# A change to a kernel

A Trainium2 kernel in raw Bass. Each change is traced through the code before it is run; then its result is given, and at the end why.

## The inputs

From the reference program:

~~~python
kernel_name = 'mk_adaln_d2_jaxref_r8_2b6df9'
~~~

The reference program's inputs, by name, type and shape:

~~~text
L0_attn_x: float32 [2, 512, 512]
L0_attn_wq: float32 [512, 4096]
L0_attn_wk: float32 [512, 1024]
L0_attn_wv: float32 [512, 1024]
L0_attn_wo: float32 [4096, 512]
L0_ffn_W: float32 [512, 512]
L0_ffn_bias: float32 [512]
L0_ffn_A: float32 [16, 16, 512]
L0_ffn_Bf: float32 [16, 512, 16]
L0_ffn_coeffs: float32 [16]
L0_ffn_scales: float32 [16]
L0_c: float32 [2, 512]
L0_wmod: float32 [512, 3072]
L1_attn_Wq_down: float32 [512, 64]
L1_attn_Wq_up: float32 [64, 512]
L1_attn_Wq_rope: float32 [512, 8192]
L1_attn_Wkv_down: float32 [512, 64]
L1_attn_Wk_up: float32 [64, 512]
L1_attn_Wv_up: float32 [64, 512]
L1_attn_Wk_rope: float32 [512, 64]
L1_attn_Wo: float32 [512, 512]
L1_ffn_base_W: float32 [512, 512]
L1_ffn_base_b: float32 [512]
L1_ffn_router_W: float32 [15, 512]
L1_ffn_router_b: float32 [15]
L1_ffn_A: float32 [8, 16, 512]
L1_ffn_B: float32 [8, 512, 16]
L1_ffn_expert_map: int32 [15]
L1_c: float32 [2, 512]
L1_wmod: float32 [512, 3072]
~~~

## The kernel

This version passes the check below. Parts that the changes do not touch are left out, as marked.

~~~python
from contextlib import ExitStack
import concourse.bass as bass
from concourse import mybir
F32 = mybir.dt.float32
F32R = mybir.dt.float32r
I32 = mybir.dt.int32
ALU = mybir.AluOpType
ACT = mybir.ActivationFunctionType
AX = mybir.AxisListType
P = 128
B, S, D = 2, 512, 512
KT = D // P
TB = S // P
NT = B * TB
# ... lines 15 to 22 left out
H1, HD1, LAT, ROPE = 128, 4, 64, 64
PAIRS = H1 // 2
UNITS = PAIRS * B
EARLY = B * (KT - 1)
TAIL = UNITS - 10
CR = 4 * HD1
SLOTS = [(0, 0), (0, 1), (1, 0), (1, 1), (0, 2), (0, 3), (1, 2), (1, 3)]
E1, R1 = 8, 16
F_PAD = 256
G_PAD = 1280
W_PAD = 720
NR = 2 * E1 - 1
SCALING = 2.0
def exists(v, n):
    return not isinstance(v, int) or 0 <= v < n
def wait(eng, sem, v):
    if not isinstance(v, int) or v > 0:
        eng.wait_ge(sem, v)
def adaln_two_layers(nc, a, out):
    x_in, out_t = (v.rearrange("b (t p) d -> p (b t) d", p=P) for v in (a["L0_attn_x"], out))
    scratch = lambda name, shape: nc.dram_tensor(name, shape, F32, kind="Internal").ap()
    qc_d = scratch("qc_d", (B, H1, HD1, 2, S))
    kc_d = scratch("kc_d", (B, H1, 2, HD1, S))
    o_d = scratch("o_d", (B, H1, 2, 8, S))
    ctx = ExitStack()
    with ctx:
        def sbuf_in(stack):
            return lambda name, shape, dt=F32: stack.enter_context(nc.sbuf_tensor(name, shape, dt))
        sb = sbuf_in(ctx)
        sem = lambda name: ctx.enter_context(nc.semaphore(name))
        bank = [ctx.enter_context(nc.psum_tensor(f"bank{i}", [P, 512], F32)) for i in range(8)]
        x = sb("x", [P, NT, D])
        hT_hi = sb("hT_hi", [P, KT, B * S], F32R)
        hT_lo = sb("hT_lo", [P, KT, B * S], F32R)
        ident = sb("ident", [P, P])
        cT = sb("cT", [P, 2, B, KT])
        silu_e = sb("silu_e", [P, 2, B, KT])
        silu_d = sb("silu_d", [P, 2, B, KT])
        rowsum = sb("rowsum", [P, 32])
        with ExitStack() as early:
            sbe = sbuf_in(early)
# ... lines 64 to 73 left out
        l0 = ctx.enter_context(ExitStack())
        sb0 = sbuf_in(l0)
# ... lines 76 to 98 left out
        with ExitStack() as pro:
            sbp = sbuf_in(pro)
# ... lines 101 to 114 left out
        l0.close()
        gate = sb("gate", [P, 3, B, D])
        pre = ctx.enter_context(ExitStack())
        sbq = sbuf_in(pre)
        dn = sbq("dn", [P, KT, P])
        kr = sbq("kr", [P, KT, P])
        dn_hi = sbq("dn_hi", [P, KT, P], F32R)
        dn_lo = sbq("dn_lo", [P, KT, P], F32R)
        kr_hi = sbq("kr_hi", [P, KT, P], F32R)
        kr_lo = sbq("kr_lo", [P, KT, P], F32R)
        up = sbq("up", [P, D])
        vup = sbq("vup", [P, D])
# ... lines 127 to 134 stand in the diff
        fw = sbf("fw", [P, KT, D])
        fbf = sbf("fbf", [P, KT, ER0])
        fa = sbf("fa", [P, 2, D])
        fco = sbf("fco", [16, 2])
        fcw = sbf("fcw", [16, 1])
        fer = sbf("fer", [P, 2])
        expand = sbf("expand", [16, ER0])
        sbf("w_pad", [P, W_PAD])
        wm1 = sbf("wm1", [P, 3, KT, D])
        xn1 = sbf("xn1", [P, NT, D])
        full1 = sbf("full1", [P, 4, S])
        fbias = sbf("fbias", [P, D])
# ... lines 147 to 153 left out
        fg = sbf("fg", [P, 2, D])
        f0.close()
        l1 = ctx.enter_context(ExitStack())
        sb1 = sbuf_in(l1)
        sb1("l_pad", [P, F_PAD])
        k2 = sb1("k2", [P, B, 2, S], F32R)
        km = sb1("km", [P, B, 2, S], F32R)
        q2 = sb1("q2", [P, 4, 2, S], F32R)
        vp = sb1("vp", [P, 2, TB, 2, 32])
        mcol = sb1("mcol", [P, 2, 4, 32], F32R)
        wst = sb1("wst", [P, 2, KT, P])
        mrow = sb1("mrow", [P, 2, 4 * 32])
# ... lines 166 to 172 stand in the diff
        l1.close()
        pre.close()
        f1 = ctx.enter_context(ExitStack())
        sbg = sbuf_in(f1)
        oo_hi = sbg("oo_hi", [P, KT - 1, B * S], F32R)
        oo_lo = sbg("oo_lo", [P, KT - 1, B * S], F32R)
        num0 = sbg("num0", [P, 2, S])
        dnm0 = sbg("dnm0", [P, 2, S])
        num1 = sbg("num1", [P, 2, S])
        oo3_hi = sbg("oo3_hi", [P, B * S], F32R)
# ... lines 183 to 188 stand in the diff
        sbh = sbuf_in(g1)
        xn2 = sbh("xn2", [P, NT, D])
        full2 = sbh("full2", [P, 4, S])
        lg = sbh("lg", [P, NT, NR])
        lmax = sbh("lmax", [P, NT])
        lsum = sbh("lsum", [P, NT])
        lrec = sbh("lrec", [P, NT])
        prob = sbh("prob", [P, NT, NR])
        cmpg = sbh("cmpg", [P, NT, NR, NR])
        cmpe = sbh("cmpe", [P, NT, NR, NR])
        rank = sbh("rank", [P, NT, NR])
        kept = sbh("kept", [P, NT, 16])
# ... lines 201 to 217 left out
        lb = sbh("lb", [P, KT, E1, R1])
        lbT_hi = sbh("lbT_hi", [P, D], F32R)
        lbT_lo = sbh("lbT_lo", [P, D], F32R)
        bbias = sbh("bbias", [P, D])
        rbias = sbh("rbias", [P, NR])
        emap_i = sbh("emap_i", [16, 1], I32)
        emap = sbh("emap", [16, 1])
        ecol = sbh("ecol", [16, P])
        ehot = sbh("ehot", [16, P])
        before = sbh("before", [P, NR, NR])
        g1.close()
        NORM = [(xn0, full0, 0, 0), (xn1, full1, 0, 2), (xn1, full1, 1, 0), (xn2, full2, 1, 2)]
        WM, MODROW, ROW_SLOT = (wm0, wm1), (modrow0, modrow1), (0, 1, 2, 0, 1, 3)
        GROWS, GSIGN = (grows0, grows1), (gated, gsign1)
        GATE_CHUNKS = (2, 5)
        x_loaded = [sem(f"x_loaded{b}") for b in range(B)]
        ident_loaded, cond_loaded, rope_loaded = (sem(n) for n in ("ident_loaded", "cond_loaded", "rope_loaded"))
        silu_zeroed, silu_exp, silu_step = sem("silu_zeroed"), sem("silu_exp"), sem("silu_step")
        wm_loaded = [sem(f"wm_loaded{i}") for i in range(3)]
        mod_mm, mod_row, mod_used, col_ready = (sem(n) for n in ("mod_mm", "mod_row", "mod_used", "col_ready"))
        gate_step, gate_rows, gate_bc, gate_ready = (sem(n) for n in ("gate_step", "gate_rows", "gate_bc", "gate_ready"))
        ln_stats, ln_aggr, ln_eps, ln_std, ln_rstd, ln_norm, ln_trans, ln_full, ln_hi, ln_lo, ln_lo_odd = (
            sem(f"ln_{n}") for n in ("stats", "aggr", "eps", "std", "rstd", "norm", "trans", "full", "hi", "lo", "lo_odd"))
        kv_loaded, q_loaded, wo_loaded = sem("kv_loaded"), sem("q_loaded"), sem("wo_loaded")
        w_hi_done, w_split, wo_hi_done, wo_split = sem("w_hi_done"), sem("w_split"), sem("wo_hi_done"), sem("wo_split")
        proj_done, proj_free = sem("proj_done"), sem("proj_free")
        rope_sum, rope_hi, rope_split, v_hi_done = sem("rope_sum"), sem("rope_hi"), sem("rope_split"), sem("v_hi_done")
        scores0, rowmax0, masked0, exp0, rden0, probs0 = (sem(n) for n in ("scores0", "rowmax0", "masked0", "exp0", "rden0", "probs0"))
        trans0, pT_hi_done, pT_split, pv0 = sem("trans0"), sem("pT_hi_done"), sem("pT_split"), sem("pv0")
        oT_hi_done, oT_split, wo_mm, wo_gated, attn0_added = (sem(n) for n in ("oT_hi_done", "oT_split", "wo_mm", "wo_gated", "attn0_added"))
        f_loaded, f_cw, f_er_mm, f_er, f_as, fbias_loaded = (sem(n) for n in ("f_loaded", "f_cw", "f_er_mm", "f_er", "f_as", "fbias_loaded"))
        f_tr, f_trs, f_mg, f_hi, f_split = (sem(n) for n in ("f_tr", "f_trs", "f_mg", "f_hi", "f_split"))
        f_mm, f_bias, f_gated, f_added = (sem(n) for n in ("f_mm", "f_bias", "f_gated", "f_added"))
        pre_loaded, pre_hi, pre_split, lat_mm, lat_ready = (sem(n) for n in ("pre_loaded", "pre_hi", "pre_split", "lat_mm", "lat_ready"))
        kr_mm, kr_hi_done, kr_split, zeroed = sem("kr_mm"), sem("kr_hi_done"), sem("kr_split"), sem("zeroed")
        c_mm, c_hi_done, c_split, vc_mm, vc_ready = (sem(n) for n in ("c_mm", "c_hi_done", "c_split", "vc_mm", "vc_ready"))
        c_stored = [sem(f"c_stored{i}") for i in range(4)]
        wr_loaded = [sem(f"wr_loaded{i}") for i in range(2)]
        wr_hi_done, wr_split = sem("wr_hi_done"), sem("wr_split")
        qr_mm, q2_hi, q1_hi, q1_split = sem("qr_mm"), sem("q2_hi"), sem("q1_hi"), sem("q1_split")
        mc_loaded, k2c_loaded, m_loaded = ([sem(f"{n}{i}") for i in range(2)] for n in ("mc_loaded", "k2c_loaded", "m_loaded"))
        ones_set = sem("ones_set")
        max_mm, max_done, m_turned = sem("max_mm"), sem("max_done"), sem("m_turned")
        scores1, exp1, pv1, vp_ready, o_copied = (sem(n) for n in ("scores1", "exp1", "pv1", "vp_ready", "o_copied"))
        o_stored = [sem(f"o_stored{i}") for i in range(2)]
        sums_loaded = [sem(f"sums_loaded{b}") for b in range(B)]
        o_added, o_rden, o_normed, oo_hi_done, oo_split, o_last, o_last_den = (
            sem(n) for n in ("o_added", "o_rden", "o_normed", "oo_hi_done", "oo_split", "o_last", "o_last_den"))
        wo1_loaded, wo1_hi_done, wo1_split, wo1_mm, wo1_gated, attn1_added = (
            sem(n) for n in ("wo1_loaded", "wo1_hi_done", "wo1_split", "wo1_mm", "wo1_gated", "attn1_added"))
        g_loaded, g_tr, g_hi, g_lo, g_const = (sem(n) for n in ("g_loaded", "g_tr", "g_hi", "g_lo", "g_const"))
        r_part, r_copied, r_mm, r_step, r_exp, r_kept, r_ktr, r_ktc = (
            sem(n) for n in ("r_part", "r_copied", "r_mm", "r_step", "r_exp", "r_kept", "r_ktr", "r_ktc"))
        r_wmm, r_wexp, r_hmm, r_hfull, r_hhi, r_hlo = (sem(n) for n in ("r_wmm", "r_wexp", "r_hmm", "r_hfull", "r_hhi", "r_hlo"))
        g_mm, g_bias, g_gated, g_added, stored = (sem(n) for n in ("g_mm", "g_bias", "g_gated", "g_added", "stored"))
        spare = sem("spare")
# ... lines 274 to 287 left out
            return ps if i != KT + 2 else ps.rearrange("p (k n) -> p k n", k=KT)[:, :, 0:NR]
        X_ADDED = [(attn0_added, NT * HKV), (f_added, NT), (attn1_added, NT)]
        wq, wk, wv, wo = a["L0_attn_wq"], a["L0_attn_wk"], a["L0_attn_wv"], a["L0_attn_wo"]
        wq_v, wk_v, wv_v = (w.rearrange("(k p) n -> p k n", p=P) for w in (wq, wk, wv))
        wo_v = wo.rearrange("(h p) n -> p h n", p=P)
        wr_v = a["L1_attn_Wq_rope"].rearrange("(k p) n -> p k n", p=P)
        wmod_v = [a[f"L{l}_wmod"].rearrange("(p k) n -> p k n", k=KT) for l in range(2)]
        W_TILE = {"K": 0, "V": 1, "Q0": 2, "Q1": 3, "Q2": 4, "Q3": 5}
        ROPE_NO = {"K": 0, "Q0": 1, "Q1": 2, "Q2": 3, "Q3": 4}
        block = ctx.enter_context(nc.Block())
        @block.sync
        def _(sp):
            sp.dma_start(cT[:, 0], a["L0_c"].rearrange("b (p k) -> p b k", k=KT)).then_inc(cond_loaded, 16)
            sp.dma_start(cT[:, 1], a["L1_c"].rearrange("b (p k) -> p b k", k=KT)).then_inc(cond_loaded, 16)
            for t in range(NT):
                sp.dma_start(x[:, t], x_in[:, t]).then_inc(x_loaded[t // TB], 16)
            def load_wmod(l, c):
                i = 6 * l + c
                wait(sp, mod_mm, i - 2)
                sp.dma_start(WM[l][:, i % 3], wmod_v[l][:, :, c * D:(c + 1) * D]).then_inc(wm_loaded[i % 3], 16)
            def hold(semaphore, v):
                if not isinstance(v, int) or v > 0:
                    sp.wait_ge(semaphore, v)
                    sp.sem_inc(spare, 1)
            def load_kv(n):
                if exists(n, HKV):
                    hold(w_split, 6 * n)
                    sp.dma_start(st_kv[:, 0], wk_v[:, :, bass.ts(n, HD)]).then_inc(kv_loaded, 16)
                    sp.dma_start(st_kv[:, 1], wv_v[:, :, bass.ts(n, HD)]).then_inc(kv_loaded, 16)
                    sp.dma_start(st_q[:], wq_v[:, :, bass.ts(n, GQ * HD)]).then_inc(q_loaded, 16)
            def load_wo(n):
                if exists(n, HKV):
# ... lines 320 to 357 left out
                sp.dma_start(dn[:, :, w * LAT:(w + 1) * LAT], a[name].rearrange("(k p) n -> p k n", p=P)).then_inc(pre_loaded, 16)
            for w in range(2):
                sp.dma_start(kr[:, :, w * ROPE:(w + 1) * ROPE],
                             a["L1_attn_Wk_rope"].rearrange("(k p) n -> p k n", p=P)).then_inc(pre_loaded, 16)
            sp.dma_start(up[0:LAT], a["L1_attn_Wq_up"]).then_inc(pre_loaded, 16)
            sp.dma_start(up[LAT:P], a["L1_attn_Wk_up"]).then_inc(pre_loaded, 16)
            sp.dma_start(vup[LAT:P], a["L1_attn_Wv_up"]).then_inc(pre_loaded, 16)
            def load_rope_weights(p, par):
                if exists(p, PAIRS):
                    hold(wr_split, p - 1)
                    sp.dma_start(wst[:, par], wr_v[:, :, bass.ts(p, P)]).then_inc(wr_loaded[par], 16)
            sp.wait_ge(mod_mm, 12)
            load_rope_weights(0, 0)
            load_rope_weights(1, 1)
            def store_content(m):
                for b in range(B):
                    for w, halves in enumerate((qc_d[b].rearrange("h c g s -> g h c s"), kc_d[b].rearrange("h g c s -> g h c s"))):
                        i = 2 * b + w
                        sp.wait_ge(c_split, 4 * m + i + 1)
                        for g, src in enumerate((c_hi, c_lo)):
                            sp.dma_start(halves[g, 32 * m:32 * m + 32], src[:, i].bitcast(F32)).then_inc(c_stored[i], 16)
            def rows(h):
                return slice(ROPE, ROPE + CR) if h == 0 else slice(0, CR)
            def key_rows(v):
                return v.rearrange("o g c s -> (g c) o s").broadcast_to([2 * HD1, 2, S])
            def query_rows(v):
                return v.rearrange("o c g s -> o (c g) s").broadcast_to([2, 2 * HD1, S])
            def maxrow(h):
                return ROPE + CR if h == 0 else CR
            def period(u, k):
                v, vb = u + 1, (k + 1) % 2
                if exists(v, UNITS):
# ... lines 390 to 394 left out
                if exists(v, UNITS):
# ... lines 396 to 405 left out
                if exists(v, UNITS):
                    vb = (k + 1) % 2
                    hold(o_copied, v + 1)
# ... lines 409 to 414 left out
                if exists(v, UNITS):
# ... lines 416 to 420 left out
            def pairs(u, k, ahead):
                if isinstance(u, int):
# ... lines 423 to 428 left out
            for i in range(4):
                sp.wait_ge(c_stored[i], 32)
# ... lines 431 to 439 left out
            for i in range(4):
                sp.wait_ge(c_stored[i], 32 * KT)
# ... lines 442 to 445 left out
            def load_sums(n):
                b, m = n % 2, n // 2
                for par in range(2):
                    for dst, r in zip(SUMS[b], (0, HD1)):
                        sp.dma_start(dst[:, par], o_d[b, 32 * m:32 * m + 32, par, r:r + HD1]).then_inc(sums_loaded[b], 16)
# ... lines 451 to 460 left out
            for u in range(TAIL, UNITS + 1):
                n = u - TAIL
                if n < EARLY:
                    wait(sp, oo_split, n - 1)
                    load_sums(n)
                if u == UNITS:
                    load_last_sums(0)
                period(u, u % 4)
                if u == UNITS - 5:
                    sp.wait_ge(wr_split, PAIRS)
                    load_wo1((0, 1))
                if u == UNITS - 3:
                    sp.wait_ge(wo1_split, 2)
                    load_wo1((2, 3))
            load_last_sums(1)
            sp.wait_ge(o_copied, UNITS)
            sp.dma_start(bw[:], a["L1_ffn_base_W"].rearrange("(k p) d -> p k d", p=P)).then_inc(g_loaded, 16)
            sp.dma_start(la[:], a["L1_ffn_A"].rearrange("e r d -> (e r) d")).then_inc(g_loaded, 16)
            sp.dma_start(rw[0:NR], a["L1_ffn_router_W"]).then_inc(g_loaded, 16)
            for k in range(KT):
                sp.dma_start(lb[:, k], a["L1_ffn_B"].rearrange("e (k p) r -> k p e r", p=P)[k]).then_inc(g_loaded, 16)
            for dst, name in ((bbias, "L1_ffn_base_b"), (rbias, "L1_ffn_router_b")):
                sp.dma_start(dst[:], a[name].rearrange("(o n) -> o n", o=1).partition_broadcast(P)
                             .rearrange("p o n -> p (o n)")).then_inc(g_loaded, 16)
            sp.dma_start(emap_i[0:NR], a["L1_ffn_expert_map"].rearrange("(e o) -> e o", o=1)).then_inc(g_loaded, 16)
            sp.dma_start(ecol[:], a["expert_of_column"]).then_inc(g_loaded, 16)
            sp.dma_start(before[:].rearrange("p n m -> p (n m)"),
                         a["entry_before"].rearrange("n m -> (n m)").rearrange("(o k) -> o k", o=1).partition_broadcast(P)
                         .rearrange("p o n -> p (o n)")).then_inc(g_loaded, 16)
# ... lines 490 to 494 left out
        def _(pool):
# ... lines 496 to 530 left out
            def kv_head(n, last):
                for b in range(B):
                    half = 2 * n + b
                    if not (isinstance(n, int) and n == 0 and b == 0):
# ... lines 535 to 560 left out
            for t in range(NT):
                pool.wait_ge(f_gated, t + 1)
                pool.tensor_tensor(x[:, t], x[:, t], fg[:, t % 2], ALU.add).then_inc(f_added, 1)
# ... lines 564 to 574 left out
            pool.memset(vp[:], 0.0).then_inc(zeroed, 1)
# ... lines 576 to 579 left out
            pool.memset(vp[:, :, :, :, HD1:2 * HD1], 1.0).then_inc(zeroed, 1)
            def split_rope_weights(p, par):
                if exists(p, PAIRS):
# ... lines 583 to 609 left out
                        .then_inc(wo1_split, 1)
            sums_add(0)
            for n in range(EARLY):
                if n in (1, 3):
                    split_rope_weights(PAIRS - 2 + n // 2, n // 2)
                sums_times(n)
                if n + 1 < EARLY:
                    sums_add(n + 1)
                sums_low(n)
            wo1_low((0, 1))
            wo1_low((2, 3))
            for b in range(B):
                pool.wait_ge(sums_loaded[b], 64 * KT)
                o = SUMS[b][0]
                pool.tensor_tensor(o[:, 0], o[:, 0], o[:, 1], ALU.add).then_inc(o_last, 1)
            for t in range(NT):
                pool.wait_ge(wo1_gated, t + 1)
                pool.tensor_tensor(x[:, t], x[:, t], og[:, t % 2], ALU.add).then_inc(attn1_added, 1)
            for b in range(B):
                norm(3, b)
            for t in range(NT):
                pool.wait_ge(g_gated, t + 1)
                pool.tensor_tensor(x[:, t], x[:, t], gg[:, t % 2], ALU.add).then_inc(g_added, 1)
        @block.scalar
        def _(act):
            act.wait_ge(cond_loaded, 32)
            act.activation(silu_e[:], cT[:], ACT.Exp, scale=-1.0).then_inc(silu_exp, 1)
            def mod_rows(l, chunks):
                for c in chunks:
                    i = 6 * l + c
# ... lines 640 to 651 left out
            def norm(ph, b):
# ... lines 653 to 655 left out
                for j in range(KT * b, KT * b + KT):
# ... lines 657 to 659 left out
                    act.activation(full[:, j % 4], norm_bank(ph, j)[:], ACT.Identity, bias=modc[:, l, v, k, b:b + 1],
                                   scale=modc[:, l, v + 1, k, b:b + 1]).then_inc(ln_full, 1)
# ... lines 662 to 674 left out
            def exps(slot, qb):
# ... lines 676 to 678 left out
                for h in range(GQ):
                    e = act.activation(probs[:, i, h, c], probs[:, i, h, c], ACT.Exp, bias=nmax[:, i, h:h + 1], scale=1.0,
                                       accum_out=den[:, i, h:h + 1])
                e.then_inc(exp0, 1)
            def weights_high(slot, qb):
                act.wait_ge(trans0, slot + 1)
                for kb in range(1 if qb == 0 else 0, 2):
                    e = act.activation(pT_hi[:, kb], bank[2 + kb][:], ACT.Copy)
                e.then_inc(pT_hi_done, 1)
            def kv_head(n, last):
                for b in range(B):
# ... lines 690 to 693 left out
                    if isinstance(n, int) and n == 0 and b == 0:
# ... lines 695 to 762 left out
            for b in range(B):
                act.wait_ge(kr_mm, b + 1)
                act.activation(k1[:, b], bank[6 + b][:], ACT.Copy)
                act.activation(km[0:ROPE, b, 0], bank[6 + b][0:ROPE], ACT.Copy)
                act.activation(km[ROPE:P, b, 1], bank[6 + b][ROPE:P], ACT.Copy).then_inc(kr_hi_done, 1)
            def content_high(m):
                for i in range(4):
                    act.wait_ge(c_mm, 4 * m + i + 1)
                    wait(act, c_stored[i], 32 * m)
                    act.activation(c_hi[:, i], bank[i][:], ACT.Copy).then_inc(c_hi_done, 1)
            content_high(0)
            for t in range(NT):
                act.wait_ge(vc_mm, t + 1)
                act.activation(vc[:, t], bank[4 + t % 2][:], ACT.Copy).then_inc(vc_ready, 1)
            act.sem_inc(exp1, 4)
            def q_high(z, k):
                if exists(z, UNITS):
                    act.wait_ge(qr_mm, z + 1)
                    act.activation(q2[0:ROPE, k % 4, 0], bank[6][0:ROPE], ACT.Copy)
                    act.activation(q2[ROPE:P, k % 4, 1], bank[6][ROPE:P], ACT.Copy).then_inc(q2_hi, 1)
            def q_high_again(z, k):
                if exists(z, UNITS):
                    act.wait_ge(q2_hi, z + 1)
                    act.activation(q1[0:ROPE, k % 4, 0], q2[0:ROPE, k % 4, 0], ACT.Copy)
                    act.activation(q1[ROPE:P, k % 4, 1], q2[ROPE:P, k % 4, 1], ACT.Copy).then_inc(q1_hi, 1)
            def period(u, k, pair):
# ... lines 789 to 806 stand in the diff
                for k in range(2, 6):
                    period(4 * g + k, k, lambda n, k=k: 2 * g + (k + n) // 2)
            def sums_high(n):
                b, m = n % 2, n // 2
                at = slice(b * S, (b + 1) * S)
                act.wait_ge(o_normed, n + 1)
                src = SUMS[b][0][:, 0]
                dst = oo_hi[:, m, at] if m < KT - 1 else oo3_hi[:, at]
                act.activation(dst, src, ACT.Copy).then_inc(oo_hi_done, 1)
            def wo1_high(ks):
                act.wait_ge(qr_mm, UNITS)
                act.wait_ge(wo1_loaded, 16 * (ks[-1] + 1))
                for k in ks:
                    act.activation(wo1_hi[:, k], wst[:, k % 2].rearrange("p k n -> p (k n)"), ACT.Copy).then_inc(wo1_hi_done, 1)
            for u in range(TAIL, UNITS + 1):
# ... lines 822 to 824 left out
                if u == UNITS - 3:
                    wo1_high((0, 1))
                if u == UNITS - 2:
# ... lines 828 to 844 left out
            act.activation(prob[:], lg[:], ACT.Exp).then_inc(r_exp, 1)
# ... lines 846 to 848 left out
            for b in range(B):
                act.wait_ge(r_wmm, b + 1)
                act.activation(wexp[:, b * S:(b + 1) * S], bank[(4, 7)[b]][:], ACT.Copy, scale=SCALING).then_inc(r_wexp, 1)
# ... lines 852 to 855 left out
        def _(dve):
# ... lines 857 to 870 left out
            def clamp_gates(l):
                src, sign, g = gate_sums(l), GSIGN[l][0:2 * 32], GROWS[l]
                dve.wait_ge(mod_used, 6 * l + 6)
                dve.tensor_scalar(sign, src, 0.0, 2.0, ALU.is_ge, ALU.mult).then_inc(gate_step, 1)
                dve.wait_ge(gate_step, 3 * l + 1)
                dve.tensor_scalar(sign, sign, -1.0, None, ALU.add).then_inc(gate_step, 1)
                dve.wait_ge(gate_step, 3 * l + 2)
                dve.tensor_tensor(g[:], src, sign, ALU.mult).then_inc(gate_step, 1)
                dve.wait_ge(gate_step, 3 * l + 3)
                dve.scalar_tensor_tensor(g[:], g[:], 0.25, sign, ALU.max, ALU.mult).then_inc(gate_rows, 1)
            def norm_stats(ph, b, part=range(TB)):
                tiles = range(TB * b, TB * b + TB)
                for t in (TB * b + i for i in part):
                    if ph == 0:
                        dve.wait_ge(x_loaded[b], 16 * TB)
                    else:
                        added, count = X_ADDED[ph - 1]
                        dve.wait_ge(added, count - NT + t + 1)
                    dve.bn_stats(stats[:, t], x[:, t]).then_inc(ln_stats, 1)
                if TB - 1 not in part:
                    return
                for t in tiles:
                    dve.wait_ge(ln_stats, NT * ph + t + 1)
                    dve.bn_aggr(mean_var[:, t], stats[:, t]).then_inc(ln_aggr, 1)
                dve.wait_ge(ln_aggr, NT * ph + TB * (b + 1))
                at = slice(TB * b, TB * b + TB)
                dve.tensor_scalar(var_eps[:, at], mean_var[:, at, 1], EPS, None, ALU.add).then_inc(ln_eps, 1)
            def norm_rows(ph, b):
                at = slice(TB * b, TB * b + TB)
# ... lines 900 to 914 left out
            def split_weights(n, tiles):
                for m in tiles:
# ... lines 917 to 921 left out
                    if not isinstance(n, int) or n > 0:
# ... lines 923 to 925 left out
            def split_wo(n):
                dve.wait_ge(wo_loaded, 16 * n + 16)
                wait(dve, wo_mm, 8 * n)
                dve.tensor_copy(wo_hi[:], st_wo[:]).then_inc(wo_hi_done, 1)
            def evacuate(half, name, b):
# ... lines 931 to 942 left out
                wait(dve, rope_split, 5 * half + ROPE_NO[name] - 1)
# ... lines 944 to 946 left out
            def mask(slot, qb):
# ... lines 948 to 950 left out
                dve.sem_inc(spare, 1)
                for h in range(GQ):
                    ps = bank[h // 2][:, (h % 2) * 2 * P:(h % 2 + 1) * 2 * P]
                    e = dve.tensor_tensor_reduce(probs[:, i, h, c], ps[:, c], window[:, c], float(HD) ** -0.5, -3e38, ALU.add, ALU.max,
# ... lines 955 to 967 left out
            def weights_low(slot, qb):
                dve.wait_ge(pT_hi_done, slot + 1)
                for kb in range(1 if qb == 0 else 0, 2):
                    e = dve.tensor_tensor(pT_lo[:, kb], bank[2 + kb][:], pT_hi[:, kb].bitcast(F32), ALU.subtract)
# ... lines 972 to 976 left out
            def gate_attention(slot, b):
                dve.wait_ge(wo_mm, slot + 1)
                if isinstance(slot, int) and slot == 0:
                    dve.wait_ge(gate_ready, 1)
                wait(dve, attn0_added, slot)
                dve.tensor_tensor(gated[:], bank[5][:], gate_a0[:, b], ALU.mult).then_inc(wo_gated, 1)
            def kv_head(n, last):
                for b in range(B):
                    half, slot, nb = 2 * n + b, 8 * n + 4 * b, 1 - b
                    more = not (last and b == 1)
                    if not (isinstance(n, int) and n == 0 and b == 0):
# ... lines 988 to 1078 left out
            for t in range(NT):
# ... lines 1080 to 1084 left out
                wait(dve, f_added, t - 1)
# ... lines 1086 to 1096 left out
            def split_rope_weights(p, par, use):
                if exists(p, PAIRS):
                    dve.wait_ge(wr_loaded[par], 16 * use + 16)
                    wait(dve, qr_mm, 2 * p - 2)
# ... lines 1101 to 1103 left out
            for b in range(B):
                dve.wait_ge(kr_hi_done, b + 1)
                dve.tensor_tensor(k2[0:ROPE, b, 0], bank[6 + b][0:ROPE], k1[0:ROPE, b].bitcast(F32), ALU.subtract)
                dve.tensor_tensor(k2[ROPE:P, b, 1], bank[6 + b][ROPE:P], k1[ROPE:P, b].bitcast(F32), ALU.subtract).then_inc(kr_split, 1)
            def content_low(m):
                for i in range(4):
                    dve.wait_ge(c_hi_done, 4 * m + i + 1)
                    dve.tensor_tensor(c_lo[:, i], bank[i][:], c_hi[:, i].bitcast(F32), ALU.subtract).then_inc(c_split, 1)
            content_low(0)
            dve.wait_ge(vc_ready, NT)
            def q_low(z, k):
                if exists(z, UNITS):
                    dve.wait_ge(q2_hi, z + 1)
                    dve.tensor_tensor(q1[ROPE:P, k % 4, 0], bank[6][0:ROPE], q2[0:ROPE, k % 4, 0].bitcast(F32), ALU.subtract)
                    dve.tensor_tensor(q1[0:ROPE, k % 4, 1], bank[6][ROPE:P], q2[ROPE:P, k % 4, 1].bitcast(F32), ALU.subtract)\
                       .then_inc(q1_split, 1)
            def sums_reciprocal(n, part):
                if exists(n, EARLY):
# ... lines 1122 to 1126 left out
            def maxima(w, k, use, n=-1):
                if exists(w, UNITS):
                    wait(dve, m_loaded[k % 2], 32 * use)
                    for i in range(8):
                        dve.wait_ge(max_mm, 8 * w + i + 1)
                        dve.tensor_reduce(mcol[:, k % 2, i % 4, i // 4:i // 4 + 1], bank[4 + i % 2][:], AX.X, ALU.max, negate=True)\
                           .then_inc(max_done, 1)
                        if i in (1, 3):
                            sums_reciprocal(n - 1, slice((i + 3) * S // 8, (i + 5) * S // 8))
                        if i in (6, 7):
                            sums_reciprocal(n, slice((i - 6) * S // 4, (i - 5) * S // 4))
                    dve.wait_ge(max_done, 8 * w + 8)
# ... lines 1139 to 1145 stand in the diff
            def period(u, k, pair, quad, n=-1):
                q_low(u + 2, k + 2)
                if isinstance(u, int) and 0 < u + 3 < KT:
# ... lines 1149 to 1156 stand in the diff
                for k in range(2, 6):
                    period(4 * g + k, k, lambda n, k=k: 2 * g + (k + n) // 2, lambda n, k=k: g + (k + n) // 4)
            for u in range(TAIL, UNITS):
                period(u, u % 4, lambda n, u=u: (u + n) // 2, lambda n, u=u: (u + n) // 4, u - TAIL)
            def last_sums(b):
                o, d = SUMS[b]
                dve.wait_ge(sums_loaded[b], 64 * KT)
                dve.tensor_tensor(d[:, 0], d[:, 0], d[:, 1], ALU.add).then_inc(o_last_den, 1)
                dve.wait_ge(o_last_den, b + 1)
                dve.reciprocal(d[:, 1], d[:, 0]).then_inc(o_rden, 1)
                dve.wait_ge(o_rden, EARLY + b + 1)
                dve.wait_ge(o_last, b + 1)
# ... lines 1169 to 1178 left out
            dve.wait_ge(o_copied, UNITS)
# ... lines 1180 to 1184 left out
            def gate_attention1(t):
                dve.wait_ge(wo1_mm, t + 1)
                wait(dve, attn1_added, t - 1)
# ... lines 1188 to 1238 left out
            chain(dve.tensor_scalar(rank[:], rank[:], float(E1), None, ALU.is_lt))
# ... lines 1240 to 1248 left out
            for t in range(NT):
# ... lines 1250 to 1252 left out
                wait(dve, g_added, t - 1)
                dve.tensor_tensor(gg[:, t % 2], gu[:, t % 2], gate[:, 2, t // TB], ALU.mult).then_inc(g_gated, 1)
        @block.tensor
        def _(pe):
# ... lines 1257 to 1264 left out
            def mod(l, c):
                i = 6 * l + c
                pe.wait_ge(wm_loaded[i % 3], 16 * (i // 3 + 1))
                wait(pe, mod_row, i - 1)
# ... lines 1269 to 1304 left out
            def project(half, name, b, n):
                e = TURNS * half + TURN[name]
                ps = bank[6 + (b + TURN[name]) % 2]
                wait(pe, proj_free, e - 1)
# ... lines 1309 to 1318 left out
            def scores(slot, half, b, qb):
                if qb == 0:
                    pe.wait_ge(rope_split, 5 * half + 5)
                wait(pe, masked0, slot)
                c = slice(P, 2 * P) if qb == 0 else slice(0, 2 * P)
                keys = slice(0, P) if qb == 0 else slice((qb - 1) * P, (qb + 1) * P)
                for h in range(GQ):
                    q = slice(qb * P, (qb + 1) * P)
                    ps = bank[h // 2][:, (h % 2) * 2 * P:(h % 2 + 1) * 2 * P]
                    mm3(ps[:, c], [(qT_hi[b][:, h, q], qT_lo[b][:, h, q], kT_hi[:, b, keys], kT_lo[:, b, keys])],
                        scores0 if h == GQ - 1 else None)
            def transposes(slot, qb):
                pe.wait_ge(probs0, slot + 1)
                wait(pe, pT_split, slot)
                for kb in range(1 if qb == 0 else 0, 2):
                    for h in range(GQ):
                        e = pe.transpose(bank[2 + kb][:, h * P:(h + 1) * P], probs[:, qb % 2, h, kb * P:(kb + 1) * P], ident[:])
                e.then_inc(trans0, 1)
            def sum_values(slot, half, b, qb):
# ... lines 1338 to 1340 left out
                wait(pe, oT_split, slot)
                mm3(bank[4][:], [(v_hi[:, b, qb - 1 + kb], v_lo[:, b, qb - 1 + kb], pT_hi[:, kb], pT_lo[:, kb])
                                 for kb in range(1 if qb == 0 else 0, 2)], pv0)
            def project_out(slot, n):
                pe.wait_ge(oT_split, slot + 1)
                pe.wait_ge(wo_split, n + 1)
                wait(pe, wo_gated, slot)
                mm3(bank[5][:], [(oT_hi[:, h], oT_lo[:, h], wo_hi[:, h], wo_lo[:, h]) for h in range(GQ)], wo_mm)
            def kv_head(n, last):
                for b in range(B):
# ... lines 1351 to 1353 left out
                    scores(slot + 1, half, b, 1)
                    if more:
                        project(half + 1, "Q0", nb, n + b)
                    if isinstance(n, int) and n == 0 and b == 0:
# ... lines 1358 to 1363 left out
                    scores(slot + 2, half, b, 2)
# ... lines 1365 to 1371 left out
                    scores(slot + 3, half, b, 3)
# ... lines 1373 to 1380 left out
                    if more:
                        scores(slot + 4, half + 1, nb, 0)
# ... lines 1383 to 1399 left out
            scores(0, 0, 0, 0)
# ... lines 1401 to 1445 left out
            def ffn(t):
                wait(pe, f_bias, t - 3)
# ... lines 1448 to 1477 left out
            def content(m):
                for b in range(B):
                    for w in range(2):
                        i = 2 * b + w
                        rows = slice(LAT * w, LAT * w + LAT)
                        wait(pe, c_split, 4 * (m - 1) + i + 1 if m else 0)
# ... lines 1484 to 1487 left out
            for t in range(NT):
                wait(pe, vc_ready, t - 1)
# ... lines 1490 to 1492 left out
            def rope_queries(z, k, pair, ks, first, last):
                if exists(z, UNITS):
                    b = k % 2
                    par = (k % 4) // 2
                    if first:
                        wait(pe, q1_split, z)
                        pe.wait_ge(wr_split, pair + 1)
                    at = slice(b * S, (b + 1) * S)
                    for kk in ks:
                        pe.matmul(bank[6][:], wr_hi[:, par, kk], hT_hi[:, kk, at], start=(kk == 0), stop=False)
                        pe.matmul(bank[6][:], wr_hi[:, par, kk], hT_lo[:, kk, at], start=False, stop=False)
                        e = pe.matmul(bank[6][:], wr_lo[:, par, kk], hT_hi[:, kk, at], start=False, stop=(kk == KT - 1))
                    if last:
                        e.then_inc(qr_mm, 1)
            def max_scores(w, k, i, use):
                if exists(w, UNITS):
                    h, b = i // 4, k % 2
                    if i == 0:
                        pe.wait_ge(q2_hi, w + 1)
                        pe.wait_ge(mc_loaded[b], 64 * use + 64)
                    wait(pe, max_done, 8 * w + i - 1)
                    pe.matmul(bank[4 + i % 2][:], q2[:, k % 4, h, i % 4:S:4], km[:, b, h], start=True, stop=True).then_inc(max_mm, 1)
            def scores1_slot(u, k, s, use):
                if exists(u, UNITS):
                    h, kb = SLOTS[s]
                    if s == 0:
                        pe.wait_ge(q1_hi, u + 1)
                        pe.wait_ge(q1_split, u + 1)
                        pe.wait_ge(m_loaded[k % 2], 32 * use + 32)
                        pe.wait_ge(k2c_loaded[k % 2], 32 * use + 32)
                    pe.wait_ge(exp1, 8 * u + s + 1)
# ... lines 1524 to 1564 stand in the diff
                    content(u + 4)
                if u == -1:
                    pe.wait_ge(c_split, 4 * KT)
                    pe.wait_ge(ones_set, 64)
            with pe.Fori(1, TAIL // 4) as g:
                for k in range(2, 6):
                    period(4 * g + k, k, lambda n, k=k: 2 * g + (k + n) // 2)
            for u in range(TAIL, UNITS + 1):
                period(u, u % 4, lambda n, u=u: (u + n) // 2)
            pe.wait_ge(o_copied, UNITS)
            pe.wait_ge(wo1_split, KT)
            pe.wait_ge(oo_split, 6)
# ... lines 1577 to 1700 left out
~~~

## The check

Each version is built for the chip and then run in the instruction-level simulator with its race detector on. The run must end, and the outputs must be finite and agree with the reference within bounds. A version can fail by a data race, a semaphore race, a deadlock, NaN or inf, wrong values, a read of memory that it has not written, or a refusal by the build. The simulator fills memory that was never written with NaN and refuses most reads of bytes that still belong to an earlier tile.

## Change 1, to the kernel above

~~~diff
--- before.py
+++ after.py
@@ -127,8 +127,11 @@
         lat = sbq("lat", [P, B * S])
         with ExitStack() as rows1:
             modrow1 = sbuf_in(rows1)("modrow1", [P, 4, D])
-        c_hi = sbq("c_hi", [P, 4, S], F32R)
-        c_lo = sbq("c_lo", [P, 4, S], F32R)
+        with ExitStack() as contents:
+            sbc = sbuf_in(contents)
+            c_hi = sbc("c_hi", [P, 4, S], F32R)
+            c_lo = sbc("c_lo", [P, 4, S], F32R)
+        pT_odd = sbq("pT_odd", [P, 8, S])
         f0 = ctx.enter_context(ExitStack())
         sbf = sbuf_in(f0)
         sbf("f_pad", [P, F_PAD])
@@ -166,7 +169,7 @@
         k1 = sb1("k1", [P, B, S], F32R)
         vc = sb1("vc", [P, NT, H1 * HD1])
         q1 = sb1("q1", [P, 4, 2, S], F32R)
-        pT = sb1("pT", [P, 8, S])
+        pT_even = sb1("pT_even", [P, 8, S])
         wr_hi = sb1("wr_hi", [P, 2, KT, P], F32R)
         wr_lo = sb1("wr_lo", [P, 2, KT, P], F32R)
         ost = sb1("ost", [P, 2, S])
@@ -183,6 +186,7 @@
         oo3_lo = sbg("oo3_lo", [P, B * S], F32R)
         og = sbg("og", [P, 2, D])
         f1.close()
+        PT = (pT_even, pT_odd)
         wo1_hi, wo1_lo = hT_hi[:, :, 0:D], hT_hi[:, :, D:2 * D]
         SUMS = ((num0, dnm0), (num1, dnm1))
         g1 = ctx.enter_context(ExitStack())
@@ -789,18 +793,21 @@
                 q_high(u + 2, k + 2)
                 if isinstance(u, int) and 0 < u + 3 < KT:
                     content_high(u + 3)
+                if isinstance(u, int) and u == 1:
+                    for i in range(4):
+                        act.wait_ge(c_stored[i], 32 * KT)
                 for s in range(8):
                     if s == 6:
                         q_high_again(u + 2, k + 2)
-                    if s == 2:
+                    if s == 3:
                         if exists(u - 1, UNITS):
-                            act.wait_ge(pv1, 2 * u + 1)
+                            act.wait_ge(pv1, u)
                             wait(act, o_stored[(k + 1) % 2], 64 * pair(-1))
                             act.activation(ost[:, (k + 1) % 2], bank[7][:], ACT.Copy).then_inc(o_copied, 1)
                     if exists(u, UNITS):
                         act.wait_ge(scores1, 8 * u + s + 1)
-                        wait(act, pv1, 2 * u + s // 4)
-                        act.activation(pT[:, s], bank[s % 4][:], ACT.Exp, scale=float((HD1 + ROPE) ** -0.5)).then_inc(exp1, 1)
+                        wait(act, pv1, u - 1)
+                        act.activation(PT[k % 2][:, s], bank[s % 4][:], ACT.Exp, scale=float((HD1 + ROPE) ** -0.5)).then_inc(exp1, 1)
             for u in range(-3, 6):
                 period(u, u % 4, lambda n, u=u: (u + n) // 2)
             with act.Fori(1, TAIL // 4) as g:
@@ -1139,7 +1146,7 @@
                     dve.transpose(mrow[:, k % 2].rearrange("p (r i) -> p i r", i=4), mcol[:, k % 2].bitcast(F32)).then_inc(m_turned, 1)
             def values(v, k, pair):
                 if exists(v, UNITS):
-                    wait(dve, pv1, 2 * v - 1)
+                    wait(dve, pv1, v - 1)
                     dve.tensor_copy(vp[:, k % 2, :, :, 0:HD1],
                                     vc[:, TB * (k % 2):TB * (k % 2) + TB, bass.ds(pair * 8, 8)]
                                     .rearrange("p t (h d) -> p t h d", h=2)).then_inc(vp_ready, 1)
@@ -1149,8 +1156,8 @@
                     content_low(u + 3)
                 if k % 2 == 0:
                     split_rope_weights(pair(4), (k // 2) % 2, quad(4))
+                maxima(u + 2, k + 2, pair(2), n)
                 values(u + 1, k + 1, pair(1))
-                maxima(u + 2, k + 2, pair(2), n)
             for u in range(-3, 6):
                 period(u, u % 4, lambda n, u=u: (u + n) // 2, lambda n, u=u: (u + n) // 4)
             with dve.Fori(1, TAIL // 4) as g:
@@ -1524,41 +1531,44 @@
                     t = slice(kb * P, (kb + 1) * P)
                     pe.matmul(bank[s % 4][:], k1[:, k % 2, t], q1[:, k % 4, h], start=True, stop=False)
                     pe.matmul(bank[s % 4][:], k2[:, k % 2, h, t], q2[:, k % 4, h], start=False, stop=True).then_inc(scores1, 1)
-            def sum_slots(u, k, c):
-                if exists(u, UNITS):
-                    pe.wait_ge(exp1, 8 * u + 4 * c + 8)
-                    if c == 0:
-                        pe.wait_ge(vp_ready, u + 1)
-                        wait(pe, o_copied, u)
-                    for s in range(4 * c, 4 * c + 4):
+            def sum_unit(w, k):
+                if exists(w, UNITS):
+                    pe.wait_ge(exp1, 8 * w + 12)
+                    pe.wait_ge(vp_ready, w + 1)
+                    wait(pe, o_copied, w)
+                    for s in range(8):
                         h, kb = SLOTS[s]
                         j = 2 * h + kb % 2
-                        e = pe.matmul(bank[7][32 * j:32 * j + 32, :], vp[:, k % 2, kb, h], pT[:, s], start=(c == 0), stop=(c == 1))
+                        e = pe.matmul(bank[7][32 * j:32 * j + 32, :], vp[:, k % 2, kb, h], PT[k % 2][:, s], start=(s < 4), stop=(s >= 4))
                     e.then_inc(pv1, 1)
-            pe.sem_inc(pv1, 1)
             def period(u, k, pair):
-                scores1_slot(u, k, 0, pair(0))
-                scores1_slot(u, k, 1, pair(0))
-                sum_slots(u - 1, k - 1, 1)
-                scores1_slot(u, k, 2, pair(0))
-                max_scores(u + 2, k + 2, 0, pair(2))
-                scores1_slot(u, k, 3, pair(0))
-                max_scores(u + 2, k + 2, 1, pair(2))
-                scores1_slot(u, k, 4, pair(0))
-                rope_queries(u + 3, k + 3, pair(3), [0], True, False)
-                max_scores(u + 2, k + 2, 2, pair(2))
-                scores1_slot(u, k, 5, pair(0))
-                rope_queries(u + 3, k + 3, pair(3), [1], False, False)
-                max_scores(u + 2, k + 2, 3, pair(2))
-                sum_slots(u, k, 0)
-                max_scores(u + 2, k + 2, 4, pair(2))
-                scores1_slot(u, k, 6, pair(0))
-                rope_queries(u + 3, k + 3, pair(3), [2], False, False)
-                max_scores(u + 2, k + 2, 5, pair(2))
-                scores1_slot(u, k, 7, pair(0))
-                max_scores(u + 2, k + 2, 6, pair(2))
-                rope_queries(u + 3, k + 3, pair(3), [3], False, True)
-                max_scores(u + 2, k + 2, 7, pair(2))
+                def content_scores(s):
+                    scores1_slot(u, k, s, pair(0))
+                def maximum(i):
+                    max_scores(u + 2, k + 2, i, pair(2))
+                def queries(kk):
+                    rope_queries(u + 3, k + 3, pair(3), [kk], kk == 0, kk == KT - 1)
+                content_scores(0)
+                content_scores(1)
+                queries(0)
+                maximum(0)
+                content_scores(2)
+                maximum(1)
+                sum_unit(u - 1, k - 1)
+                content_scores(3)
+                maximum(2)
+                content_scores(4)
+                queries(1)
+                maximum(3)
+                content_scores(5)
+                maximum(4)
+                queries(2)
+                content_scores(6)
+                maximum(5)
+                content_scores(7)
+                maximum(6)
+                queries(3)
+                maximum(7)
             for u in range(-3, 6):
                 period(u, u % 4, lambda n, u=u: (u + n) // 2)
                 if u < 0:
~~~

### Trace

1. Hunks, in order.
 - c_hi and c_lo move into a closed stack `contents`. A new `pT_odd` [P,8,S] is taken from `sbq`.
 - pT becomes `pT_even` in l1.
 - `PT = (pT_even, pT_odd)`.
 - ScalarE: a wait on c_stored[0..3] at u == 1. The output copy from bank 7 moves from s == 2 to s == 3, with pv1 threshold `u`. The exp waits `pv1, u - 1` and writes `PT[k % 2]`.
 - VectorE: `values` waits `pv1, v - 1` and moves after `maxima`.
 - TensorE: `sum_slots` (two halves) becomes `sum_unit` (whole unit, one pv1 increment). The initial `sem_inc(pv1, 1)` goes. The period order changes over banks 0-3, 4/5, 6 and 7.

2. pv1 counting. After the sums of units 0..w, pv1 = w+1. The exp of unit u overwrites the buffer of unit u-2, so it needs pv1 = u-1, and `wait(act, pv1, u - 1)` asks that. For u=0 and u=1 the helper skips the wait. Unit 2 waits for 1, unit 60 for 59, unit 127 for 126. The copy in period u takes unit u-1 and waits for pv1 = u. `values(v)` rewrites vp[v%2], last read by unit v-2, and waits for v-1. All three match. Any pv1 use in left-out lines cannot be seen.

3. exp1 starts at 4. `sum_unit(w)` waits for 8w+12, which is all 8 exps of unit w. In PE period u it stands after `content_scores(2)`, so it needs 8u+4, meaning every exp of unit u-1. Those scores were issued in period u-1. ScalarE reaches the bank 7 copy after exps 0..2 of unit u, whose scores are issued before `sum_unit(u-1)`. No cycle appears. The next sum waits for `o_copied, w`, which that copy supplies. At u = 128 the scores do not exist and only `sum_unit(127)` runs; the ScalarE loop also reaches UNITS.

4. Bank 7 flags. SLOTS gives j = 0,1,2,3 for s = 0..3 and again 0,1,2,3 for s = 4..7. Each 32-partition quadrant therefore gets one start matmul, then one stop matmul. By the Trainium skill's PSUM page the zero region is bank × written quadrants, so no start clears another group.

5. Does the earlier `queries(0)` overwrite bank 6 while it is being read? `wait(pe, q1_split, z)` with z = u+3 waits for `q_low(u+2)`, first in DVE period u. That in turn waits for q2_hi from `q_high(u+2)`, first in ACT period u. DVE gets there after `maxima(u+1)` and `values(u)`, which need PE only through period u-1. This is ordered and live. `values` after `maxima` still gives vp_ready for unit u in period u-1, ahead of its use in PE period u+1.

6. Does pT_odd collide with the contents? c_hi is 4·512·4 = 8192 bytes and so is c_lo; pT_odd is 16384, so it covers exactly these two. The last contents are m=3, written in period 0. The first odd exp is u=1 and waits for c_stored[i] ≥ 128 for all i, the full count. SP waits for c_split before each store, so the DVE reads of c_hi are covered too. Whether SP issues `store_content(3)` before it needs o_copied of unit 0 depends on lines 431 to 439, which are left out; no cycle can be shown from printed lines.

7. What else shares those bytes later? pT was in l1; pT_odd is in `pre`. After `l1.close()` and `pre.close()`, f1 is laid from the start of `pre`. Offsets in `pre`, per partition:
 - dn, kr, dn_hi, dn_lo, kr_hi, kr_lo: 6·2048 = 12288.
 - up and vup: 4096, giving 16384.
 - lat: 4096, giving 20480.
 - pT_odd: 20480 to 36864.

 Offsets in f1, from the same start:
 - oo_hi: 3·1024·4 = 12288, so 0 to 12288.
 - oo_lo: 12288 to 24576.
 - num0: 24576 to 28672.
 - dnm0: 28672 to 32768.
 - num1: 32768 to 36864.

 pT_odd slot s sits at 20480 + 2048s. So oo_lo's last third (m=2) lies over slots 0-1, num0 over 2-3, dnm0 over 4-5 and num1 over 6-7. Before the change these bytes were c_hi and c_lo, dead long before the tail. num1 ends exactly at the old end of c_lo.

8. Is pT_odd dead when f1 tiles are first written? UNITS = 128, TAIL = 118, EARLY = 6. In SP's tail, u=118 gives n=0. `wait(sp, oo_split, n - 1)` has value -1 and is skipped, then `load_sums(0)` sends `sp.dma_start(dst[:, par], o_d[...])` into num0 and dnm0. Units 119, 121, 123, 125 and 127 are still to write and read pT_odd, and unit 117 may be in flight.

9. Could some wait order the two? The exp of unit 119 waits for scores1 and `pv1, 118`, neither of which involves sums_loaded. The PE sum waits for exp1, vp_ready and o_copied, also without it. In the other direction, SP's printed gates before `load_sums(0)` are the preceding periods. The visible `hold(o_copied, v + 1)` has slot (k+1)%2, so SP's period 117 appears to store unit 116, which says nothing of unit 117's sum in PE period 118. Even a stricter hold could not order the load against unit 119's exps, since SP must run period 118 afterwards and no ScalarE wait counts sums_loaded before an exp.

10. Are the f1 values still needed across those exps? Yes. Pool's `sums_add` and `sums_times` and DVE's `sums_reciprocal(n, ...)` in `maxima` run through the tail on num0, dnm0 and num1. ScalarE's `sums_high` reads `SUMS[b][0]`. Meanwhile the exps of units 119 to 127 write slots 2..7 over them. `load_sums(1)` at u=119 writes num1 over slots 6-7, beside the exps of unit 119. By the DMA page, such a DMA's data is known to have landed only at its full completion count, and nothing on the ScalarE exp path or the PE sum path waits for sums_loaded.

11. Weighing. The pv1 recount, the bank 7 groups, the moved queries and the c_stored handover all hold. The space total does not grow. The fault is the lifetime of pT_odd: it lives in the region that the early output sums reuse from unit 118, while odd units run to 127. The DMA into num0/dnm0 and the exp writes and matmul reads of pT_odd touch the same bytes with no order, which the race detector should meet first. Wrong values would follow without it. The unseen SP order around `store_content(3)` leaves a smaller chance of a hang earlier. Forecast: a data race in the tail.

Verdict before the run: it fails with a data race (chance of passing: 4 in 100).

### Result

The version failed with a data race.

~~~text
RaceCondition: Single-core race (core 0)
READ(pT_odd) without proper synchronization with prior op WRITE(num0) that updates sums_loaded0 to 16, but this READ only waited on sums_loaded0 >= 0. The prior op is SDMA packets on HWDGE queue of SP (qSPDynamicHW) engines 0,1,2,3,4,5,6,7,8,9,10,11,12,13,14,15 (#1605 on engine 0).
Prior Instruction I-658 :  SP DMACopy wait:S[o_stored1]>=3072 out=[dt.float32@num0_set:[[1024, 128], [1, 1], [1, 512]]] in=[dt.float32@o_d_set:[[8192, 32], [512, 4], [1, 512]]] queue=qSPDynamicHW mode=Copy oob_is_err=True cce_op=AluOpType.bypass single_packet=False ant_dge_precooked=False  update:S[sums_loaded0]+=16
Current Instruction I-8184 :  PE Matmult out=[dt.float32@bank7_set+32768:[[512, 32], [1, 512]]] in=[dt.float32@pT_odd_set+1024:[[4096, 128], [1, 512]], dt.float32@vp_set+288:[[512, 128], [1, 32]]] start_tensor_calc=True stop_tensor_calc=False tile_size=(128, 32) tile_position=(0, 64) 
~~~

## Trying a fix

Steps 7 to 9 found this. SP's I-658 is the first `load_sums(0)` write, raising `sums_loaded0` to 16; PE's I-8184 reads `pT_odd` at +1024, which is slot 2 under `num0`, having counted 0. The tail must leave `pT_odd`, and overlap nothing loaded while unit 117 is in flight.

~~~diff
--- before.py
+++ after.py
@@ -178,9 +178,9 @@
         f1 = ctx.enter_context(ExitStack())
         sbg = sbuf_in(f1)
-        oo_hi = sbg("oo_hi", [P, KT - 1, B * S], F32R)
-        oo_lo = sbg("oo_lo", [P, KT - 1, B * S], F32R)
         num0 = sbg("num0", [P, 2, S])
         dnm0 = sbg("dnm0", [P, 2, S])
         num1 = sbg("num1", [P, 2, S])
+        oo_hi = sbg("oo_hi", [P, KT - 1, B * S], F32R)
+        oo_lo = sbg("oo_lo", [P, KT - 1, B * S], F32R)
         oo3_hi = sbg("oo3_hi", [P, B * S], F32R)
         oo3_lo = sbg("oo3_lo", [P, B * S], F32R)
@@ -188,4 +188,6 @@
         f1.close()
         PT = (pT_even, pT_odd)
+        def pT_of(u, k):
+            return pT_even if isinstance(u, int) and u >= TAIL else PT[k % 2]
         wo1_hi, wo1_lo = hT_hi[:, :, 0:D], hT_hi[:, :, D:2 * D]
         SUMS = ((num0, dnm0), (num1, dnm1))
@@ -807,6 +809,6 @@
                     if exists(u, UNITS):
                         act.wait_ge(scores1, 8 * u + s + 1)
-                        wait(act, pv1, u - 1)
-                        act.activation(PT[k % 2][:, s], bank[s % 4][:], ACT.Exp, scale=float((HD1 + ROPE) ** -0.5)).then_inc(exp1, 1)
+                        wait(act, pv1, u if isinstance(u, int) and u > TAIL else u - 1)
+                        act.activation(pT_of(u, k)[:, s], bank[s % 4][:], ACT.Exp, scale=float((HD1 + ROPE) ** -0.5)).then_inc(exp1, 1)
             for u in range(-3, 6):
                 period(u, u % 4, lambda n, u=u: (u + n) // 2)
@@ -1540,5 +1542,5 @@
                         h, kb = SLOTS[s]
                         j = 2 * h + kb % 2
-                        e = pe.matmul(bank[7][32 * j:32 * j + 32, :], vp[:, k % 2, kb, h], PT[k % 2][:, s], start=(s < 4), stop=(s >= 4))
+                        e = pe.matmul(bank[7][32 * j:32 * j + 32, :], vp[:, k % 2, kb, h], pT_of(w, k)[:, s], start=(s < 4), stop=(s >= 4))
                     e.then_inc(pv1, 1)
             def period(u, k, pair):
~~~

`num0`, `dnm0` and `num1` now end at 12288, below `pT_odd` at 20480. Units from 118 on use `pT_even`, and from 119 each exp waits for `pv1` at `u`, supplied after only three scores of its own unit. `oo_lo` follows `oo_hi_done`, likely after ScalarE copied unit 117. The f1 total is unchanged. Left-out tail lines and aliases, above all `dnm1`, and g1 overlays are the remaining risk; it looks moderate. Chance of passing: 80 in 100.

The patched version passed the check.

The run confirms that taking `num0`, `dnm0` and `num1` off the bytes of `pT_odd`, with the units from 118 on in `pT_even`, cures the race under the check; the patched version was not run on a chip. From unit 119 each exp waits for the previous unit's sums, so the tail gives up the exp and sum overlap that the second buffer allowed; units 0 to 117 keep both buffers. The new `f1` order and `pT_of` were tested only together. The bytes are not wholly apart: `oo_lo` and the last third of `oo_hi` still lie over `pT_odd`. Their order after unit 117's sums rests on left-out lines, as "likely" says for `oo_lo`.

## Why change 1 failed

The rule that decides the case is that two lifetimes which share bytes need an order between the last use of the one and the first write of the other. It comes from the code and the message. In the passing kernel `c_hi` and `c_lo` held these bytes and were dead by the tail, and `pT` stood in `l1`, above `num0`, `dnm0` and `num1`.

The DMA page of the Trainium skill says that a DMA's data is known to have landed only at its full completion count. The message shows no wait of the matmul on that count, and the detector found no order between the two, so a chip could also sum overwritten probabilities.

The trace in hindsight. The forecast was right, by the right cause. Steps 7 and 8 decided it: the byte offsets recount correctly, and step 8 named unit 117 as possibly in flight, which is likely the unit of the reported matmul.

Step 10 overreaches with "nothing on the ScalarE exp path or the PE sum path waits for sums_loaded". `maxima` in DVE period 118 calls `sums_reciprocal(0, ...)` before `values(119)`, so `vp_ready` for unit 119 can carry an indirect order, and `sums_high` waits for `o_normed` on ScalarE. The bodies that would settle this are left out, so step 9's claim about unit 119's exps is likewise unproved.

Step 9's reading of `hold(o_copied, v + 1)` and step 6's `store_content(3)` order rested on left-out lines. The failing run got past the latter without hanging, and the patched version ran to its end with the same lines.

To carry over. When a tile that lives through the main loop moves into a region whose stack closes before later tiles are laid out, add up the byte offsets of those later tiles and see that their first write, DMA loads included, is ordered after the moved tile's last use.
